# Attention phase: hand-synchronised tensor-engine waits on the V-round semaphore over the pair pipeline

A Trainium2 kernel in raw Bass, reviewed for correctness before it was run.

## The reference

~~~python
import numpy as np
import jax
import jax.numpy as jnp
def _softmax(x, axis=-1):
    return jax.nn.softmax(x, axis=axis)
def _gelu(x):
    return jax.nn.gelu(x, approximate=True)
def _silu(x):
    return jax.nn.silu(x)
def _sigmoid(x):
    return jax.nn.sigmoid(x)
def _layernorm(x, axis=-1, eps=1e-05):
    m = jnp.mean(x, axis=axis, keepdims=True)
    v = jnp.var(x, axis=axis, keepdims=True)
    return (x - m) / jnp.sqrt(v + eps)
def _scatter_add(tgt, idx, src, axis=0):
    return tgt.at[idx].add(src)
def _segment_sum(src, seg, n):
    return jax.ops.segment_sum(src, seg, n)
kernel_name = 'mk_macaron_d1_jaxref_r8_f1ea65'
def setup_inputs(seed: int=0):
    np.random.seed(seed)
    _w = jnp.asarray
    def _L0_attn_setup():
        import jax, jax.numpy as jnp
        import numpy as np
        B, S, D_MODEL = (4, 256, 128)
        NUM_HEADS, HEAD_DIM = (16, 64)
        EPS = 1e-06
        key = jax.random.key(seed)
        ks = jax.random.split(key, 6)
        hd = NUM_HEADS * HEAD_DIM
        scale_in = 1.0 / np.sqrt(D_MODEL)
        scale_hd = 1.0 / np.sqrt(hd)
        return {'x': jax.random.normal(ks[0], (B, S, D_MODEL), dtype=jnp.float32), 'w_q': jax.random.normal(ks[1], (D_MODEL, hd), dtype=jnp.float32) * scale_in, 'w_k': jax.random.normal(ks[2], (D_MODEL, hd), dtype=jnp.float32) * scale_in, 'w_v': jax.random.normal(ks[3], (D_MODEL, hd), dtype=jnp.float32) * scale_in, 'w_proj': jax.random.normal(ks[4], (hd, D_MODEL), dtype=jnp.float32) * scale_hd, 'b_proj': jax.random.normal(ks[5], (D_MODEL,), dtype=jnp.float32) * 0.01, 'ln_gamma': jnp.ones((D_MODEL,), dtype=jnp.float32), 'ln_beta': jnp.zeros((D_MODEL,), dtype=jnp.float32)}
    _L0_attn_in = _L0_attn_setup()
    def _L0_ffn_setup():
        import jax, jax.numpy as jnp
        import numpy as np
        BLOCK = 16
        _GRID = jnp.array([0.0, 0.5, 1.0, 1.5, 2.0, 3.0, 4.0, 6.0], dtype=jnp.float32)
        _MID = jnp.array([0.25, 0.75, 1.25, 1.75, 2.5, 3.5, 5.0], dtype=jnp.float32)
        def fp4_quant_dequant(x):
            shape = x.shape
            xb = x.reshape(shape[:-1] + (shape[-1] // BLOCK, BLOCK))
            scale = jnp.max(jnp.abs(xb), axis=-1, keepdims=True) / 6.0
            scale = jnp.maximum(scale, jnp.float32(1e-12))
            xn = xb / scale
            idx = jnp.searchsorted(_MID, jnp.abs(xn))
            q = _GRID[idx] * jnp.sign(xn) * scale
            return q.reshape(shape)
        def fp4_linear(x, w):
            xq = fp4_quant_dequant(x)
            wq = fp4_quant_dequant(w)
            return jnp.einsum('bsk,nk->bsn', xq, wq)
        key = jax.random.key(seed)
        k1, k2, k3, k4 = jax.random.split(key, 4)
        H, I = (128, 352)
        x = jax.random.normal(k1, (4, 512, H), dtype=jnp.float32)
        w_gate = jax.random.normal(k2, (I, H), dtype=jnp.float32) * 0.02
        w_up = jax.random.normal(k3, (I, H), dtype=jnp.float32) * 0.02
        w_down = jax.random.normal(k4, (H, I), dtype=jnp.float32) * 0.02
        return {'x': x, 'w_gate': w_gate, 'w_up': w_up, 'w_down': w_down}
    _L0_ffn_in = _L0_ffn_setup()
    _d = {'L0_attn_x': _L0_attn_in['x'], 'L0_attn_w_q': _L0_attn_in['w_q'], 'L0_attn_w_k': _L0_attn_in['w_k'], 'L0_attn_w_v': _L0_attn_in['w_v'], 'L0_attn_w_proj': _L0_attn_in['w_proj'], 'L0_attn_b_proj': _L0_attn_in['b_proj'], 'L0_attn_ln_gamma': _L0_attn_in['ln_gamma'], 'L0_attn_ln_beta': _L0_attn_in['ln_beta'], 'L0_ffn_w_gate': _L0_ffn_in['w_gate'], 'L0_ffn_w_up': _L0_ffn_in['w_up'], 'L0_ffn_w_down': _L0_ffn_in['w_down']}
    _x0 = _d['L0_attn_x']
    _d['L0_attn_x'] = jax.random.normal(jax.random.fold_in(jax.random.key(seed), 1), (16, 512, 128), dtype=_x0.dtype)
    del _x0
    return _d
def reference(L0_attn_x, L0_attn_w_q, L0_attn_w_k, L0_attn_w_v, L0_attn_w_proj, L0_attn_b_proj, L0_attn_ln_gamma, L0_attn_ln_beta, L0_ffn_w_gate, L0_ffn_w_up, L0_ffn_w_down):
    def _L0_attn_ref(x, w_q, w_k, w_v, w_proj, b_proj, ln_gamma, ln_beta):
        import jax, jax.numpy as jnp
        import numpy as np
        B, S, D_MODEL = (4, 256, 128)
        NUM_HEADS, HEAD_DIM = (16, 64)
        EPS = 1e-06
        def split_heads(t):
            b, s, _ = t.shape
            return t.reshape(b, s, NUM_HEADS, HEAD_DIM).transpose(0, 2, 1, 3)
        q = split_heads(x @ w_q)
        k = split_heads(x @ w_k)
        v = split_heads(x @ w_v)
        scale = HEAD_DIM ** (-0.5)
        attn = jnp.einsum('bnqd,bnkd->bnqk', q, k) * scale
        attn = jax.nn.softmax(attn, axis=-1)
        o = jnp.einsum('bnqk,bnkd->bnqd', attn, v)
        o = o.transpose(0, 2, 1, 3).reshape(x.shape[0], x.shape[1], NUM_HEADS * HEAD_DIM)
        y = o @ w_proj + b_proj + x
        mean = jnp.mean(y, axis=-1, keepdims=True)
        var = jnp.var(y, axis=-1, keepdims=True)
        y = (y - mean) * jax.lax.rsqrt(var + EPS) * ln_gamma + ln_beta
        return y
    def _L0_ffn_ref(x, w_gate, w_up, w_down):
        import jax, jax.numpy as jnp
        import numpy as np
        BLOCK = 16
        _GRID = jnp.array([0.0, 0.5, 1.0, 1.5, 2.0, 3.0, 4.0, 6.0], dtype=jnp.float32)
        _MID = jnp.array([0.25, 0.75, 1.25, 1.75, 2.5, 3.5, 5.0], dtype=jnp.float32)
        def fp4_quant_dequant(x):
            shape = x.shape
            xb = x.reshape(shape[:-1] + (shape[-1] // BLOCK, BLOCK))
            scale = jnp.max(jnp.abs(xb), axis=-1, keepdims=True) / 6.0
            scale = jnp.maximum(scale, jnp.float32(1e-12))
            xn = xb / scale
            idx = jnp.searchsorted(_MID, jnp.abs(xn))
            q = _GRID[idx] * jnp.sign(xn) * scale
            return q.reshape(shape)
        def fp4_linear(x, w):
            xq = fp4_quant_dequant(x)
            wq = fp4_quant_dequant(w)
            return jnp.einsum('bsk,nk->bsn', xq, wq)
        gate = fp4_linear(x, w_gate)
        y = fp4_linear(x, w_up)
        h = jax.nn.silu(gate) * y
        return fp4_linear(h, w_down)
    x = L0_attn_x
    x = x + 0.5 * _L0_ffn_ref(_layernorm(x, axis=-1), L0_ffn_w_gate, L0_ffn_w_up, L0_ffn_w_down)
    x = x + _L0_attn_ref(_layernorm(x, axis=-1), L0_attn_w_q, L0_attn_w_k, L0_attn_w_v, L0_attn_w_proj, L0_attn_b_proj, L0_attn_ln_gamma, L0_attn_ln_beta)
    x = x + 0.5 * _L0_ffn_ref(_layernorm(x, axis=-1), L0_ffn_w_gate, L0_ffn_w_up, L0_ffn_w_down)
    return x
_drawn_inputs = setup_inputs
def setup_inputs(seed=0):
    import zlib
    import numpy as np
    out = dict(_drawn_inputs(seed))
    spreads = {'L0_attn_ln_gamma': (1.0, 0.2), 'L0_attn_ln_beta': (0.0, 0.1)}
    factors = {'L0_attn_b_proj': 8.0,
     'L0_ffn_w_gate': 7.721,
     'L0_ffn_w_up': 7.578,
     'L0_ffn_w_down': 7.614}
    for name, (base, spread) in spreads.items():
        noise = np.random.default_rng([zlib.crc32(name.encode()), seed]).standard_normal(out[name].shape)
        drawn = base * np.exp(spread * noise) if base else spread * noise
        out[name] = jnp.asarray(drawn.astype(out[name].dtype))
    for name, factor in factors.items():
        out[name] = (out[name] * factor).astype(out[name].dtype)
    return out
~~~

## The kernel before

This version deadlocked:

~~~text
DeadlockException: Deadlock detected!
simulate(): machine quiescent with 45 timeline(s) still parked — deadlock:
  core 0 I-2183: parked on SemWait { wait: SyncWait { sync_type: semaphore, id: 181, ant_name: Some("s_rlo"), wait_mode: sem_ge_imm, wait_value: Some(124), wait_reg: None }, receive_overhead_ns: 0 }
  core 0 I-3104: parked on SemWait { wait: SyncWait { sync_type: semaphore, id: 172, ant_name: Some("s_exp"), wait_mode: sem_ge_imm, wait_value: Some(1004), wait_reg: None }, receive_overhead_ns: 8 }
  core 0 I-4791: parked on SemWait { wait: SyncWait { sync_type: semaphore, id: 159, ant_name: Some("s_q"), wait_mode: sem_ge_imm, wait_value: Some(128), wait_reg: None }, receive_overhead_ns: 8 }
  core 0 I-4794: parked on DeviceAcquire { device: Engine { engine: Activation, component: WAIT_STAGE }, role: OTHER, parts: DeviceParts { mask: 65535, mode: 0 } }
  core 0 I-5880: parked on SemWait { wait: SyncWait { sync_type: semaphore, id: 162, ant_name: Some("s_qhi"), wait_mode: sem_ge_imm, wait_value: Some(128), wait_reg: None }, receive_overhead_ns: 7 }
  core 0 I-5882: parked on DeviceAcquire { device: Engine { engine: DVE, component: WAIT_STAGE }, role: OTHER, parts: DeviceParts { mask: 65535, mode: 0 } }
  core 0 I-5883: parked on DeviceAcquire { device: Engine { engine: DVE, component: WAIT_STAGE }, role: OTHER, parts: DeviceParts { mask: 65535, mode: 0 } }
[cut]
~~~

Parts that the change does not touch are left out, as marked.

~~~python
from contextlib import ExitStack
import concourse.bass as bass
from concourse import mybir
F32 = mybir.dt.float32
F32R = mybir.dt.float32r
ALU = mybir.AluOpType
ACT = mybir.ActivationFunctionType
AX = mybir.AxisListType
B, S, D = 16, 512, 128
NH, HD = 16, 64
PAIRS = NH // 2
NP = B * PAIRS
FF = 352
T = S // 128
BLK = 16
XB = D // BLK
HB = FF // BLK
FP = 384
FT = FP // 128
STEPS = 2.0 ** 22 - 1.0
LEAST = 1.25 * 2.0 ** 22
SIXTH = 1.0 / 6.0
SIXTH_TIE = (1.0 + 2.0 ** -22) / 6.0
class Mem:
    def __init__(self, nc, ctx):
        self.nc, self.ctx = nc, ctx
    def sb(self, name, shape, dt=F32):
        return self.ctx.enter_context(self.nc.sbuf_tensor(name, shape, dt))
    def ps(self, name, shape):
        return self.ctx.enter_context(self.nc.psum_tensor(name, shape, F32))
    def sem(self, name):
        return self.ctx.enter_context(self.nc.semaphore(name))
# ... lines 33 to 36 left out
def there(n, count):
    return not isinstance(n, int) or 0 <= n < count
def wait(eng, sem, count):
    if not isinstance(count, int) or count > 0:
        eng.wait_ge(sem, count)
class Norms:
# ... lines 43 to 91 left out
class Quant:
# ... lines 93 to 108 left out
    def scales(self, nc, dve, c, i, n):
        dve.wait_ge(self.s_amax, c + 1)
        nc.vector.tensor_scalar(self.scale[i][:, 0:n], self.amax[i][:, 0:n], -SIXTH, -1e-12, ALU.mult, ALU.min)
        nc.vector.tensor_scalar(self.scale_tie[i][:, 0:n], self.amax[i][:, 0:n], SIXTH_TIE, 1e-12,
                                ALU.mult, ALU.max).then_inc(self.s_scales, 1)
# ... lines 114 to 142 left out
def make_program(nc, x_in, w_q, w_k, w_v, w_proj, b_proj, gamma_in, beta_in, w_gate, w_up, w_down, out):
# ... lines 144 to 146 left out
    with ExitStack() as whole:
# ... lines 148 to 155 left out
        x1 = nc.dram_tensor("x1", (B, 128, T * D), F32, kind="Internal").ap()
        Y = mem.sb("Y", [128, B, T * D])
# ... lines 158 to 166 left out
        def ffn_block(last):
            tag = "L" if last else "F"
            LAG_N, LAG_A, LAG_H, LAG_B, LAG_C = (0, 1, 2, 3, 4) if last else (4, 0, 1, 2, 3)
            LOOP = range(3, B // 2)
            with ExitStack() as scope:
# ... lines 172 to 192 left out
                EPS = (1e-5, 1e-6 if last else 1e-5)
# ... lines 194 to 216 left out
                NW = FT * FP
# ... lines 218 to 241 left out
                with nc.Block() as block:
                    @block.sync
                    def _(sp):
                        if not last:
                            wraw = h[1][:, 0:NW].rearrange("p (k f) -> p k f", k=3)
                            sp.wait_ge(s_pad, 1)
# ... lines 248 to 296 left out
                    def _(dve):
                        if not last:
                            dve.wait_ge(s_wraw, 80)
                            qh.maxima(nc, h[1][:, 0:NW], 1)
# ... lines 301 to 306 left out
                        def step(j, par):
# ... lines 308 to 310 left out
                            k = T * HB
                            if not last and isinstance(j, int) and 2 <= 2 * j + par < 5:
                                kw = 2 * j + par - 2
                                dve.wait_ge(s_whi, kw + 1)
# ... lines 315 to 332 left out
                            if tN:
                                if not last:
                                    dve.wait_ge(s_res, cN + 1)
                                norms.stats_of(nc, y_of(cN) if last else xout[iN][:, :], 1, par)
                            if tA or tN:
                                if isinstance(j, int):
                                    groups = sum(min(max(c + 1, 0), B) for c in (cA, cN))
                                else:
                                    groups = cA + cN + 2
                                norms.moments(nc, dve, 2 * j + par, groups, par, slots(tA, tN), EPS)
                            hidden(0)
                            if tA or tN:
                                if not last:
                                    wait(dve, norms.out[1], min(cN - 1, B) if isinstance(cN, int) else cN - 1)
                                norms.shift(nc, dve, 2 * j + par, par, slots(tA, tN))
                            if tB:
# ... lines 349 to 372 left out
                    def _(pool):
                        if not last:
                            g.memset(h[1][:, :], 0.0).then_inc(s_pad, 1)
                            g.memset(ident[:, :], 0.0).then_inc(s_ident, 1)
# ... lines 377 to 386 left out
                        def step(j, par):
                            (cN, iN), (cA, iA), (cB, iB) = (stage(j, par, lag) for lag in (LAG_N, LAG_A, LAG_B))
                            tN, tA, tB = (there(c, B) for c in (cN, cA, cB))
                            if tB:
                                qh.divide(nc, pool, cB + W0, blocks(h[iB][:, :]), iB, T * HB)
                            if tA or tN:
                                norms.root(nc, pool, neg_half, 2 * j + par, par, slots(tA, tN))
                            if tA:
                                qx.divide(nc, pool, cA, blocks(xn[iA][:, :]), iA, T * XB)
                            if tN and not last:
                                pool.wait_ge(norms.out[1], cN + 1)
                                g.tensor_tensor(tiles(y_of(cN)), tiles(xm[iN][:, :]), each_tile(bproj),
# ... lines 399 to 409 left out
                    def _(act):
                        if not last:
                            qh.magics(nc, act, 0, 1, NW // BLK)
                            for k in range(3):
# ... lines 414 to 417 left out
                        def step(j, par):
                            (cN, iN), (cA, iA), (cH, iH), (cB, iB), (cC, iC) = (
                                stage(j, par, lag) for lag in (LAG_N, LAG_A, LAG_H, LAG_B, LAG_C))
                            tN, tA, tH, tB, tC = (there(c, B) for c in (cN, cA, cH, cB, cC))
                            if not last and isinstance(j, int) and 2 <= 2 * j + par < 5:
                                kw = 2 * j + par - 2
                                act.wait_ge(s_raw, 48)
                                a.activation(split_of(0, kw), w_raw[:, kw, :].rearrange("p (j n) -> p j n", n=128),
                                             ACT.Copy).then_inc(s_whi, 1)
                            def silu(t):
                                if tH:
                                    act.wait_ge(s_gu, 4 * cH + t + 1)
                                    wait(act, s_h, 4 * cH + t - 1)
                                    a.activation(sg[t % 2][:, :], pGU[:, t % 2, 0, 0:FF], ACT.Silu).then_inc(s_silu, 1)
                            def transposed(tt):
# ... lines 433 to 451 left out
                            if tN:
                                if not last:
                                    wait(act, s_y, cN - 1)
                                if not tA:
                                    act.wait_ge(norms.sh, 2 * j + par + 1)
                                norms.apply(nc, 1, par, xm[iN][:, :], y_of(cN) if last else xout[iN][:, :])
                            silu(2)
                            if tC:
                                act.wait_ge(s_down, cC + 1)
                                wait(act, s_out[iC], 16 * (j + (par - LAG_C - iC) // 2))
                                a.activation(xout[iC][:, :], pD[:, :], ACT.Copy).then_inc(s_res, 1)
                            silu(3)
                            if tA:
                                qx.magics(nc, act, cA, iA, T * XB)
                            if tN and not last:
                                act.wait_ge(s_nT_ps, cN + 1)
                                a.activation(xhT[:, bass.ds(cN * S, S)], pT[:, :], ACT.Copy).then_inc(s_nT, 1)
                        steps(act, step)
                    @block.tensor
                    def _(pe):
                        def tr(dst, src):
                            return pe_.transpose(dst, src, ident[:, :])
                        if not last:
                            pe.wait_ge(s_ident, 3)
                            pe.wait_ge(qh.quant, 1)
# ... lines 477 to 483 left out
                        def step(j, par):
                            (cN, iN), (cH, iH), (cC, iC) = (stage(j, par, lag) for lag in (LAG_N, LAG_H, LAG_C))
                            tN, tH, tC = (there(c, B) for c in (cN, cH, cC))
                            def gate_up(tt):
                                if tH:
                                    pe.wait_ge(s_xqT, cH + 1)
                                    for t in tt:
                                        wait(pe, s_h, 4 * cH + t - 1)
                                        for k in range(2):
                                            ins = pe_.matmul(pGU[:, t % 2, k, 0:FF], xqT[iH][:, t * 128:(t + 1) * 128],
                                                             wguT[:, k, 0:FF], start=True, stop=True)
                                        ins.then_inc(s_gu, 1)
                            if tC:
                                pe.wait_ge(qh.quant, cC + W0 + 1)
                                for t in range(T):
                                    wait(pe, s_hqT, 4 * cC + t - 1)
                                    for c in range(FT):
                                        ins = tr(pH[t % 2][:, c * 128:(c + 1) * 128], q[iC][:, t, c * 128:(c + 1) * 128])
                                    ins.then_inc(s_hqT_ps, 1)
                            if tH:
                                pe.wait_ge(qx.quant, cH + 1)
                                wait(pe, s_xqT, cH)
                                if not last:
                                    wait(pe, s_nT, cH + LAG_H - LAG_N)
                                for t in range(T):
                                    ins = tr(pT[:, t * 128:(t + 1) * 128], xq[iH][:, t * 128:(t + 1) * 128])
                                ins.then_inc(s_xqT_ps, 1)
                            gate_up((0, 1))
                            if tC:
                                if last:
                                    pe.wait_ge(s_x2y, cC + 1)
                                elif isinstance(cC, int) and cC == 0:
                                    pe.wait_ge(s_xy, 16 * B)
                                wait(pe, s_res, cC)
                                pe_.matmul(pD[:, :], ident[:, :], y_of(cC), start=True, stop=False)
                                for t in range(T):
# ... lines 520 to 524 left out
                            gate_up((2, 3))
                            if tN and not last:
                                pe.wait_ge(norms.out[1], cN + 1)
                                pe.wait_ge(s_xqT, min(cH + 1, B) if isinstance(cH, int) else cH + 1)
                                for t in range(T):
                                    ins = tr(pT[:, t * 128:(t + 1) * 128], xm[iN][:, t * 128:(t + 1) * 128])
# ... lines 531 to 535 left out
def attention(nc, wqk, wv, w_proj, ident, xhT, Y):
    v, a, g, pe_ = nc.vector, nc.scalar, nc.gpsimd, nc.tensor
    KT = S // 128
    GP = 4
    ROUNDS = KT * (NP // GP)
    SCALE = float(HD) ** -0.5
# ... lines 542 to 556 left out
    def rounds_at(i):
        if not isinstance(i, int):
            return (i + 4,)
        if i < 0:
            return (0, 1) if i == -2 else (2, 3)
        return (i + 4,) if i + 4 < ROUNDS else ()
    def round_place(p, bpar, r):
        k = r if isinstance(r, int) and r < 4 else p + 4
        return k % 4, (k // 4) % 2, (bpar if k < 8 else 1 - bpar) if k >= 4 else 0
    with ExitStack() as scope:
# ... lines 567 to 573 left out
        QH = [m.sb(f"QH{i}", [128, S], F32R) for i in range(4)]
        QL = [m.sb(f"QL{i}", [128, S], F32R) for i in range(4)]
        KH = [m.sb(f"KH{i}", [128, S], F32R) for i in range(4)]
        KL = [m.sb(f"KL{i}", [128, S], F32R) for i in range(4)]
        SH = [m.sb(f"SH{i}", [128, S], F32R) for i in range(2)]
        VA = [m.sb(f"VA{i}", [128, KT, S]) for i in range(2)]
        E = [[m.sb(f"E{kt}{hd}", [128, S]) for hd in range(2)] for kt in range(KT)]
        ES = [[m.sb(f"ES{i}{hd}", [128, S]) for hd in range(2)] for i in range(2)]
        OT = [m.sb(f"OT{i}", [128, S]) for i in range(4)]
        ON = m.sb("ON", [128, S])
        LROW = m.sb("LROW", [128, S])
        LC = [m.sb(f"LC{i}", [128, 2, 4]) for i in range(2)]
        REC = [m.sb(f"REC{i}", [128, 2, 4]) for i in range(2)]
        RC = [m.sb(f"RC{i}", [128, 2, 2, 4], F32R) for i in range(2)]
        RROW = m.sb("RROW", [128, S], F32R)
# ... lines 589 to 605 left out
        s_khi = m.sem("s_khi")
        s_va = m.sem("s_va")
        s_qlo = m.sem("s_qlo")
        s_klo = m.sem("s_klo")
# ... lines 610 to 631 left out
        with nc.Block() as block:
# ... lines 633 to 652 left out
            def _(pool):
                g.memset(ones[:, :], 1.0).then_inc(s_one, 1)
                pool.wait_ge(s_one, 1)
                def cols(b):
                    return xhT[:, b * S:(b + 1) * S] if isinstance(b, int) else xhT[:, bass.ds(b * S, S)]
                def split_hi(b, i):
                    g.tensor_tensor(xc[i][:, 0, :], cols(b), ones[:, 0:1].broadcast_to([128, S]), ALU.mult).then_inc(s_xhi, 1)
# ... lines 660 to 664 left out
                def body(b, p, bpar):
                    i = PAIRS * b + p
                    par = p % 2
                    for s in range(KT):
                        if s == 0 and p == 1 and there(b + 1, B) and there(b, B):
                            wait(pool, s_va, i + 3)
                        if s == 2 and p == 1 and there(b + 1, B) and there(b, B):
                            pool.wait_ge(s_xhi, b + 2)
                        if s == 3 and there(i - 2, NP):
                            pool.wait_ge(s_rec, i - 1)
                            g.tensor_tensor(RC[par][:, 0, :, :], REC[par][:, :, :],
                                            ones[:, 0:8].rearrange("p (h t) -> p h t", h=2), ALU.mult).then_inc(s_rhi, 1)
                        if s == 1 and there(i, NP):
                            pool.wait_ge(s_exp, 8 * i + 4)
                            wait(pool, s_l, i - 1)
                            for hd in range(2):
                                g.tensor_tensor(ES[par][hd][:, :], E[0][hd][:, :], E[1][hd][:, :], ALU.add).then_inc(s_add, 1)
                        if s in (2, 3) and there(i, NP):
                            pool.wait_ge(s_exp, 8 * i + 2 * s + 2)
                            for hd in range(2):
                                pool.wait_ge(s_add, 6 * i + 2 * s - 3 + hd)
                                g.tensor_tensor(ES[par][hd][:, :], ES[par][hd][:, :], E[s][hd][:, :], ALU.add).then_inc(s_add, 1)
                        if s == 3 and there(i - 2, NP):
                            pool.wait_ge(s_rhi, i - 1)
                            g.tensor_tensor(RC[par][:, 1, :, :], REC[par][:, :, :], RC[par][:, 0, :, :].bitcast(F32),
                                            ALU.subtract).then_inc(s_rlo, 1)
                        if s == 1 and p == 1 and there(b + 1, B) and there(b, B):
                            split_hi(b + 1, 1 - bpar)
                        if s == 2 and p == 1 and there(b + 1, B) and there(b, B):
                            split_lo(b + 1, 1 - bpar)
                steps(pool, body)
            @block.scalar
            def _(act):
                def body(b, p, bpar):
                    i = PAIRS * b + p
                    for s in range(KT):
                        if there(i, NP):
                            act.wait_ge(s_scores, 4 * i + s + 1)
                            for hd in range(2):
                                if hd == 0:
                                    wait(act, s_pv, 4 * i - 3 + s)
                                wait(act, s_add, 6 * i - 5 + hd + 2 * max(s - 1, 0))
                                a.activation(E[s][hd][:, :], pS[hd][:, :], ACT.Exp).then_inc(s_exp, 1)
                        if s == 0 and there(i - 1, NP):
                            act.wait_ge(s_pv, 4 * i)
                            wait(act, s_norm, i - 4)
                            a.activation(OT[(p - 1) % 4][:, :], pO[:, :], ACT.Copy).then_inc(s_ot, 1)
                        if s == 0 and there(i + 2, NP):
                            act.wait_ge(s_q, i + 3)
                            a.activation(QH[(p + 2) % 4][:, :], pM[:, :], ACT.Copy, scale=SCALE).then_inc(s_qhi, 1)
                        if s == 1 and there(i + 2, NP):
                            act.wait_ge(s_k, i + 3)
                            a.activation(KH[(p + 2) % 4][:, :], pM[:, :], ACT.Copy).then_inc(s_khi, 1)
                        if s == 2 and p == 2 and (not isinstance(b, int) or b > 0):
                            act.wait_ge(s_proj, PAIRS * b)
                            a.activation(batch(b - 1), pY[:, :], ACT.Copy).then_inc(s_yout, 1)
                        if s == 3 and there(i - 1, NP):
                            act.wait_ge(s_l, i)
                            wait(act, s_lc, 32 * (i - 1))
                            a.activation(LROW[0:65, :], pR[0:65, :], ACT.Copy).then_inc(s_lrow, 1)
                        if s == 3:
                            for r in rounds_at(i):
                                kt, of, _ = round_place(p, bpar, r)
                                act.wait_ge(s_v, r + 1)
                                a.activation(VA[of][:, kt, :], pM[:, :], ACT.Copy).then_inc(s_va, 1)
                steps(act, body)
            @block.vector
            def _(dve):
                for i in range(2):
                    v.memset(SH[i][:, :].bitcast(F32), 0.0)
                v.memset(RROW[:, :].bitcast(F32), 0.0)
                v.memset(nmax[:, :], 0.0)
                v.memset(onesr[:, :].bitcast(F32), 1.0).then_inc(s_ones, 1)
                v.memset(sel[:, :].bitcast(F32), 0.0).then_inc(s_zero, 1)
                v.tensor_tensor(mask[:, :], ident[:, 0:KT], ident[:, 64:64 + KT], ALU.add).then_inc(s_ones, 1)
                dve.wait_ge(s_zero, 1)
                for hd in range(2):
                    v.tensor_tensor(sel[0:4, half(hd)], ident[0:4, hd:hd + 1].broadcast_to([4, 64]),
                                    ident[0:4, 2 + hd:3 + hd].broadcast_to([4, 64]), ALU.add).then_inc(s_ones, 1)
                dve.wait_ge(s_ones, 4)
                v.memset(LROW[:, :], 1.0).then_inc(s_ones, 1)
                def maxima(x, t):
                    if there(x, NP):
                        dve.wait_ge(s_xs, 4 * x + t + 1)
                        if t == 0:
                            wait(dve, s_mrow, x)
                        for hd in range(2):
                            v.tensor_reduce(nmax[:, 64 * hd + t:64 * hd + t + 1], pX[hd][:, :], AX.X, ALU.max,
                                            negate=True).then_inc(s_max, 1)
                def body(b, p, bpar):
                    i = PAIRS * b + p
                    par = p % 2
                    for s in range(KT):
                        if s < 2:
                            maxima(i + 1, s + 2)
                        else:
                            maxima(i + 2, s - 2)
                        if s == 0 and there(i - 3, NP):
                            dve.wait_ge(s_rb, i - 2)
                            wait(dve, s_proj, i - 3)
                            v.tensor_tensor(ON[:, :], OT[(p - 3) % 4][:, :], pR[:, :], ALU.mult).then_inc(s_norm, 1)
                        if s == 0 and there(i + 2, NP):
                            dve.wait_ge(s_qhi, i + 3)
                            v.scalar_tensor_tensor(QL[(p + 2) % 4][:, :], pM[:, :], SCALE, QH[(p + 2) % 4][:, :].bitcast(F32),
                                                   ALU.mult, ALU.subtract).then_inc(s_qlo, 1)
                        if s == 1 and there(i + 2, NP):
                            dve.wait_ge(s_khi, i + 3)
                            v.scalar_tensor_tensor(KL[(p + 2) % 4][:, :], pM[:, :], 1.0, KH[(p + 2) % 4][:, :].bitcast(F32),
                                                   ALU.mult, ALU.subtract).then_inc(s_klo, 1)
                        if s == 2 and there(i + 1, NP):
                            dve.wait_ge(s_mrow, i + 2)
                            v.tensor_tensor(SH[1 - par][0:68, :].rearrange("p (t q) -> p t q", t=KT),
                                            pR[0:68, 0:128].rearrange("p (o q) -> p o q", o=1).broadcast_to([68, KT, 128]),
                                            mask[0:68, :].rearrange("p (t o) -> p t o", o=1).broadcast_to([68, KT, 128]),
                                            ALU.mult).then_inc(s_sh, 1)
                        if s == 2 and there(i - 2, NP):
                            dve.wait_ge(s_lc, 32 * (i - 1))
                            v.reciprocal(REC[par][:, :, :], LC[par][:, :, :]).then_inc(s_rec, 1)
                steps(dve, body)
            @block.tensor
            def _(pe):
                def split_product(out, w, x):
                    for n, (k, l) in enumerate(((0, 0), (0, 1), (1, 0))):
                        ins = pe_.matmul(out, w[k], x[l], start=n == 0, stop=n == 2)
                    return ins
                def scores(i, p, kt):
                    cols = slice(kt * 128, kt * 128 + 128)
                    if kt == 0:
                        pe.wait_ge(s_qlo, i + 1)
                        pe.wait_ge(s_klo, i + 1)
                        pe.wait_ge(s_sh, i + 1)
                    wait(pe, s_exp, 8 * i + 2 * kt)
                    f = p % 4
                    for n, (kk, qq) in enumerate(((KH[f], QH[f]), (KH[f], QL[f]), (KL[f], QH[f]), (onesr, SH[p % 2]))):
                        for hd in range(2):
                            lhs = kk[half(hd), :] if n == 3 else kk[half(hd), cols]
                            ins = pe_.matmul(pS[hd][:, :], lhs, qq[half(hd), :], start=n == 0, stop=n == 3)
                    ins.then_inc(s_scores, 1)
                def for_maxima(x, px, t):
                    if there(x, NP):
                        if t == 0:
                            pe.wait_ge(s_khi, x + 1)
                        wait(pe, s_max, 8 * x + 2 * t)
                        f = px % 4
                        for hd in range(2):
                            ins = pe_.matmul(pX[hd][:, :], QH[f][half(hd), t * 128:t * 128 + 128], KH[f][half(hd), :],
                                             start=True, stop=True)
                        ins.then_inc(s_xs, 1)
                def times_v(i, p, kt):
                    if there(i, NP):
                        of, j = (p // GP) % 2, p % GP
                        if j == 0:
                            pe.wait_ge(s_va, i + kt + 1)
                        if kt == 0:
                            wait(pe, s_ot, i)
                        for hd in range(2):
                            ins = pe_.matmul(pO[half(hd), :], VA[of][:, kt, j * 128 + 64 * hd:j * 128 + 64 * hd + 64],
                                             E[kt][hd][:, :], start=kt == 0, stop=kt == KT - 1)
                        ins.then_inc(s_pv, 1)
                def row_sums(i, par):
                    pe.wait_ge(s_add, 6 * i + 6)
                    if there(i + 2, NP):
                        pe.wait_ge(s_sh, i + 3)
                    for hd in range(2):
                        ins = pe_.matmul(pR[half(hd), :], ones[:, 0:64], ES[par][hd][:, :], start=True, stop=True)
                    ins.then_inc(s_l, 1)
                def project(b, p):
                    bo, po = (b, p - 3) if p >= 3 else (b - 1, p - 3 + PAIRS)
                    i = PAIRS * b + p
                    if po == 0:
                        wait(pe, s_yout, bo)
                        pe_.matmul(pY[:, :], ident[:, :], batch(bo), start=True, stop=False)
                    pe.wait_ge(s_norm, i - 2)
                    for t in range(T):
                        ins = pe_.matmul(pY[:, t * 128:(t + 1) * 128], ON[:, t * 128:(t + 1) * 128], wp[:, po, :],
                                         start=False, stop=po == PAIRS - 1 and t == T - 1)
                    ins.then_inc(s_proj, 1)
                pe.wait_ge(s_ones, 5)
                pe.wait_ge(s_one, 1)
                pe.wait_ge(s_wp, 16)
                def body(b, p, bpar):
                    i = PAIRS * b + p
                    pb = bpar if p + 2 < PAIRS else 1 - bpar
                    xs = [xc[pb][:, k, :] for k in range(2)]
                    p2 = (p + 2) % PAIRS
                    for s in range(KT):
                        if there(i, NP):
                            scores(i, p, s)
                        if s < 2:
                            for_maxima(i + 1, p + 1, s + 2)
                        else:
                            for_maxima(i + 2, p + 2, s - 2)
                        if s == 0:
                            times_v(i - 1, (p - 1) % PAIRS, KT - 1)
                        else:
                            times_v(i, p, s - 1)
                        if s == 3 and there(i - 1, NP):
                            row_sums(i - 1, 1 - p % 2)
                        if s == 0 and there(i - 3, NP):
                            pe.wait_ge(s_rrow, 64 * (i - 2))
                            pe.wait_ge(s_lrow, min(i - 1, NP) if isinstance(i, int) else i - 1)
                            pe_.matmul(pR[:, :], sel[:, :], RROW[:, :], start=True, stop=True).then_inc(s_rb, 1)
                        if s == 0 and there(i + 2, NP):
                            if p == 6:
                                pe.wait_ge(s_xc, b + 2)
                            wait(pe, s_va, i + 4 if not isinstance(i, int) or i >= 0 else (0, 2)[i + 2])
                            split_product(pM[:, :], [wqk[:, p2, 0, k, :] for k in range(2)], xs).then_inc(s_q, 1)
                        if s == 1 and there(i + 2, NP):
                            pe.wait_ge(s_qlo, i + 3)
                            split_product(pM[:, :], [wqk[:, p2, 1, k, :] for k in range(2)], xs).then_inc(s_k, 1)
                        if s == 2 and there(i + 1, NP):
                            pe.wait_ge(s_max, 8 * (i + 2))
                            if there(i - 3, NP):
                                pe.wait_ge(s_norm, i - 2)
                            pe_.transpose(pR[:, 0:128], nmax[:, :], ident[:, :]).then_inc(s_mrow, 1)
                        if s == 2 and there(i - 3, NP):
                            project(b, p)
                        if s == 3:
                            for r in rounds_at(i):
                                kt, of, xb = round_place(p, bpar, r)
                                pe.wait_ge(s_klo, i + 3 if not isinstance(i, int) else min(i + 3, NP))
                                wait(pe, s_va, r)
                                if p == 4:
                                    pe.wait_ge(s_xc, b + 2)
                                split_product(pM[:, :], [xc[xb][:, k, kt * 128:(kt + 1) * 128] for k in range(2)],
                                              [wv[:, k, of * S:of * S + S] for k in range(2)]).then_inc(s_v, 1)
                steps(pe, body)
_INS = ["L0_attn_x", "L0_attn_w_q", "L0_attn_w_k", "L0_attn_w_v", "L0_attn_w_proj", "L0_attn_b_proj",
        "L0_attn_ln_gamma", "L0_attn_ln_beta", "L0_ffn_w_gate", "L0_ffn_w_up", "L0_ffn_w_down"]
def kernel(**inputs):
    import numpy as _np
    import concourse.bacc as _bacc
    from concourse import mybir as _mybir
    from concourse.bass_utils import run_bass_kernel_spmd as _run
    nc = _bacc.Bacc("TRN2", target_bir_lowering=False, num_devices=1)
    arrays, args = {}, []
    for name in _INS:
        arr = _np.ascontiguousarray(inputs[name])
        arrays[f"in_{name}"] = arr
        args.append(nc.dram_tensor(f"in_{name}", arr.shape, _mybir.dt.from_np(arr.dtype), kind="ExternalInput").ap())
    args.append(nc.dram_tensor("out_0", (B, S, D), _mybir.dt.float32, kind="ExternalOutput").ap())
    make_program(nc, *args)
    r = _run(nc, [arrays], core_ids=[0])
    return r.results[0]["out_0"]
~~~

## The change

The attention phase runs 128 head pairs through a software pipeline over five engines, with Q, K and V projections sharing the PSUM tile `pM`. The change bounds the tensor engine's wait on `s_va` before the next Q product. In the static tail the wait now asks for at most `ROUNDS` copied V rounds, which is all there are. The last pairs' Q products can then start and the pipeline can drain into the second feed-forward block.

~~~diff
--- before.py
+++ after.py
@@ -866,9 +866,9 @@
                             pe_.matmul(pR[:, :], sel[:, :], RROW[:, :], start=True, stop=True).then_inc(s_rb, 1)
                         if s == 0 and there(i + 2, NP):
                             if p == 6:
                                 pe.wait_ge(s_xc, b + 2)
-                            wait(pe, s_va, i + 4 if not isinstance(i, int) or i >= 0 else (0, 2)[i + 2])
+                            wait(pe, s_va, i + 4 if not isinstance(i, int) else min(i + 4, ROUNDS) if i >= 0 else (0, 2)[i + 2])
                             split_product(pM[:, :], [wqk[:, p2, 0, k, :] for k in range(2)], xs).then_inc(s_q, 1)
                         if s == 1 and there(i + 2, NP):
                             pe.wait_ge(s_qlo, i + 3)
                             split_product(pM[:, :], [wqk[:, p2, 1, k, :] for k in range(2)], xs).then_inc(s_k, 1)
~~~

## The check

The check is the build for the chip, then a run in the instruction-level simulator with its race detector on. The run must end, and the outputs must be finite and agree with the reference within bounds. The ways it can end:

A. it passes
B. a data race: two accesses to the same memory (SBUF, PSUM or DRAM) that nothing orders, a PSUM bank conflict among them
C. a semaphore race: a wait that different increments can meet, or an increment or clear that is not ordered with a wait and can change what the wait sees
D. deadlock or hang: instructions wait on each other for ever, whether the build finds the cycle, the simulator stops, or the run times out
E. NaN or inf turns up in an output or on the way
F. wrong values: finite, but they differ from the reference by more than the check allows
G. a read of memory that was never written or still holds another tile's data, or an access out of bounds
H. the build refuses the kernel: no space, an operand or instruction that the hardware rules do not allow, or a check of the builder such as low-precision accumulation
I. the chip stops the program with an error

## The review, before the run

**The edited wait.** `ROUNDS = KT * (NP // GP)` = 4 · 32 = 128, and `s_va` rises once per round, so it ends at 128. Q products run while `there(i + 2, NP)`, so up to i = 125. The old count there was 129, which matches the report: `s_q` parked at 128, `s_qhi` at 128 and `s_exp` at 1004 all belong to i = 125. Now i = 124 and i = 125 both wait for 128. Round 127, issued at i = 123, is the last V user of `pM`, so the wait still covers every V copy out of `pM`. Earlier counts are unchanged.

**Other tail counts (i = 125 to 130).**
- V rounds: `rounds_at` returns `()` from i = 124. Safe.
- `s_qlo`, `s_klo`, `s_sh`: `scores(127)` needs 128 of each, and each reaches 128. Safe.
- `s_max`: the last transpose, at i = 126, needs 1024 = 8 · 128. Safe.
- `s_lrow`: `min(i - 1, NP)` asks for 127, 128, 128 at i = 128, 129, 130. Safe.
- `s_rrow`: the last wait is 64 · 128. The sync engine's code is not shown, but earlier trips used the same pattern.
- `s_proj`: 128 projections by i = 130, and ACT waits for `PAIRS * 16` = 128. Safe.
- `pR` at i = 127 and later: the transpose with its `s_norm` wait is gone, but `project` waits `s_norm >= i - 2` at s = 2, before `row_sums` at s = 3. Safe.
- `OT`: ACT waits `s_norm >= i - 4`, which frees the slot four pairs back. Safe.
- `VA` reuse: ACT waits for `s_v`, and the PE issues that product after the older `times_v` reads. Safe.

**`E`, exponentials to the PV product.** ACT writes `E[s][hd]` and increments `s_exp`; `times_v` reads it on the PE. `times_v` has no `s_exp` wait at all. It waits on `s_va` only for j = 0 and on `s_ot` only for kt = 0. The read-after-write order is borrowed from `scores`, which runs first in the same step:

`wait(pe, s_exp, 8 * i + 2 * kt)`

For s = 1..3, `scores(i, p, s)` waits for `8i + 2s`, which covers `E[s-1]`. For s = 0, `scores(i, p, 0)` waits for `8i`, which covers `E[3]` of pair i − 1. This holds for every i below 128.

At i = 128 (b = 16, p = 0), `if there(i, NP): scores(i, p, s)` is skipped. The next live call is still `times_v(i - 1, (p - 1) % PAIRS, KT - 1)`, that is `times_v(127, 7, 3)`. Here j = 3 and kt = 3, so both inner waits are skipped too.

The PE's last `s_exp` wait was in `scores(127, 7, 3)`, for 8 · 127 + 6 = 1022. The two exponentials that fill `E[3][0]` and `E[3][1]` for pair 127 raise it to 1023 and 1024. Between that wait and the read, the PE waits only in `row_sums(126)`, for `s_add >= 762`. Those adds belong to pair 126 and imply nothing about `exp(127, 3)`. The wait for 768 adds, in `row_sums(127)`, comes at s = 3 of i = 128, after the read.

So ACT's write of `E[3]` and the PE's read of it are unordered. The Trainium skill's overview says the engines run in parallel and synchronise only through semaphores. Timing may let ACT finish first, since two products and two row sums come between, but no semaphore says so. The old version stopped at i = 125 and never reached this step.

**Numerics and build.** The count expression is a Python integer in the static trips, so nothing new is built. Layouts and dtypes are unchanged.

**Least trusted place:** `times_v(127, 7, 3)` in the drain, whose only guard lives in a skipped `scores` call.

A 6%, B 82%, C 2%, D 6%, E 1%, F 2%, G 1%, H 0%, I 0%.

Forecast: B.

## The result

The version failed with a data race.

~~~text
RaceCondition: Single-core race (core 0)
WRITE(E30) without proper synchronization with prior op READ(E30) which is PE instruction #8983, but this WRITE is only synchronized with PE instructions through #8978.
Prior Instruction I-9120 :  PE Matmult out=[dt.float32@pO_set:[[512, 64], [1, 512]]] in=[dt.float32@E30_set:[[512, 128], [1, 512]], dt.float32@VA1_set+1920:[[2048, 128], [1, 64]]] start_tensor_calc=False stop_tensor_calc=True tile_size=(128, 64) tile_position=(0, 0) 
Current Instruction I-4869 : ACT Activation wait:S[s_add]>=761 out=[dt.float32@E30_set:[[512, 128], [1, 512]]] in=[dt.float32@pS0_set:[[512, 128], [1, 512]], 0, 1, 0] func=ActivationFunctionType.Exp  update:S[s_exp]++1
~~~

## The repair

A later version passed the same check. Against the failing version:

~~~diff
--- before.py
+++ after.py
@@ -811,18 +811,20 @@
                                              start=True, stop=True)
                         ins.then_inc(s_xs, 1)
                 def times_v(i, p, kt):
                     if there(i, NP):
                         of, j = (p // GP) % 2, p % GP
                         if j == 0:
                             pe.wait_ge(s_va, i + kt + 1)
                         if kt == 0:
                             wait(pe, s_ot, i)
+                        if not there(i + 1, NP):
+                            pe.wait_ge(s_exp, 8 * i + 2 * kt + 2)
                         for hd in range(2):
                             ins = pe_.matmul(pO[half(hd), :], VA[of][:, kt, j * 128 + 64 * hd:j * 128 + 64 * hd + 64],
                                              E[kt][hd][:, :], start=kt == 0, stop=kt == KT - 1)
                         ins.then_inc(s_pv, 1)
                 def row_sums(i, par):
                     pe.wait_ge(s_add, 6 * i + 6)
                     if there(i + 2, NP):
                         pe.wait_ge(s_sh, i + 3)
                     for hd in range(2):
~~~

## Why

**The lines at fault.** `times_v` reads `E[kt][hd]` on the tensor engine but never waits on `s_exp`. It relies on `scores`, which runs earlier in the same step and contains `wait(pe, s_exp, 8 * i + 2 * kt)`. That call is guarded by `if there(i, NP):`. At i = 128 the guard is false, while `times_v(i - 1, (p - 1) % PAIRS, KT - 1)` still runs as `times_v(127, 7, 3)`. There j = 3 and kt = 3, so its waits on `s_va` and `s_ot` are skipped as well.

**Decoding the two instructions.**
- ACT's wait count is `6 * i - 5 + hd + 2 * max(s - 1, 0)`. For `E30`, s = 3 and hd = 0, so the count is 6i − 1. The printed 761 gives i = 127, so I-4869 is the exponential that fills `E[3][0]` for pair 127.
- I-9120 reads `VA1_set+1920`. Since 1920 = 3 · 512 + 3 · 128 + 64 · 0, this is kt = 3, j = 3, hd = 0, with `of` = 1, hence p = 7.
- Reads for pairs up to 126 are excluded, because ACT waits for `s_pv` at 4 · 127 − 3 + 3 = 508 = 4 · 127 before this write. The read therefore belongs to `times_v(127, 7, 3)`.

**The numbers #8978 and #8983.** ACT's latest tie to the tensor engine is `act.wait_ge(s_scores, 4 * i + s + 1)`, which asks for 512 and is met by the last matmul of `scores(127, 7, 3)`. After it the tensor engine issues two matmuls of `times_v(127, 7, 2)`, two of `row_sums(126, …)`, and then the hd = 0 matmul of `times_v(127, 7, 3)`. That is the fifth, and 8983 − 8978 = 5, if waits are not numbered as separate instructions.

**Order of events.** The tensor engine's last `s_exp` wait asked for 1022. The two exponentials into `E[3]` bring the semaphore to 1023 and 1024. The only wait in between is `row_sums(126, …)` asking `s_add` for 762, which concerns pair 126. The tool calls the read the prior operation but prints no times, so which access came first in simulated time is not settled. The intended order is the write before the read.

**The edited line.** The new `min(i + 4, ROUNDS)` did not create this. It replaced an unreachable count of 129 at i = 125 by 128. The version before was parked at counts of i = 125 and never reached the drain. The missing wait is in lines the change did not touch.

**The repair.** It adds `if not there(i + 1, NP):` with `pe.wait_ge(s_exp, 8 * i + 2 * kt + 2)`. For integer i the condition holds only at i = 127, and `there` is true for loop values, so no other trip changes. The counts are 1018, 1020, 1022 and 1024. The kt = 3 wait for 1024 does the work: both writes into `E[3]` must finish first. The other three repeat what `scores(127, 7, 1..3)` already required.

This is a cure, because the producer now comes before the consumer. It closes no cycle: the two exponentials need `s_scores` 512, `s_pv` 508 and `s_add` up to 762, none of which depends on `times_v(127, 7, 3)`. The printed diff holds only these two lines, and the repaired version passed.

**Not settled.** No output of the failing version is shown, so the size of any error is unknown. `E31` has the same gap, but the tool stopped at `E30`.

## On a chip

Yes, it could do harm: nothing in the code holds the tensor engine back until ACT has written `E[3]` for pair 127, so the last product could take pair 126's or partly written exponentials and give finite wrong values for that pair, with no hang to reveal it. This rests on the code and on the Trainium skill's page "Trainium Architecture — The Big Picture", which calls unsynchronised access to the same memory by independent engines a real hazard; how the timing falls on a chip is not shown.

## The review in hindsight

The review chose the right letter and the right place. The deciding step was to ask what orders `E` for `times_v`, find that the only wait sits in `scores`, and follow both guards to i = 128: "`if there(i, NP): scores(i, p, s)` is skipped. The next live call is still `times_v(i - 1, (p - 1) % PAIRS, KT - 1)`". The counts it gave (1022 waited for, 1024 needed, `s_add` at 762 proving nothing) agree with the message and with the repair's wait for 1024.

One remark stays open: "Timing may let ACT finish first, since two products and two row sums come between". The tool lists the read as the prior operation but prints no times, so whether those four matmuls gave ACT enough time is not shown. The review drew no conclusion from the remark, and the forecast did not depend on it.

## What to carry to other kernels

When a change removes a deadlock near the end of a pipeline, trace every later trip as new code, because the deadlocked run did not execute it. For each consumer, name the wait that orders it after its producer; if that wait lives in a neighbouring call, compare the guards of the two calls on the first and last trips. Here the consumer worked one pair behind and outlived the call that carried its wait, so it needed a wait of its own there.
